# A change to a kernel

A Trainium2 kernel in Tile. Each change is traced through the code before it is run; then its result is given, and at the end why.

## The inputs

From the reference program:

~~~python
kernel_name = 'mk_prb_d1_jaxref_r4_5f4b47'
~~~

The reference program's inputs, by name, type and shape:

~~~text
L0_attn_x: float32 [4, 512, 512]
L0_attn_W_in: float32 [512, 512]
L0_attn_W_out: float32 [512, 512]
L0_attn_decay: float32 [512]
L0_attn_bias: float32 [512]
L0_ffn_wg_router: float32 [32, 512]
L0_ffn_w_gate: float32 [32, 512, 352]
L0_ffn_w_up: float32 [32, 512, 352]
L0_ffn_w_down: float32 [32, 352, 512]
L0_ffn_ws_gate: float32 [512, 704]
L0_ffn_ws_up: float32 [512, 704]
L0_ffn_ws_down: float32 [704, 512]
~~~

## The kernel

This version passes the check below.

~~~python
from contextlib import ExitStack
import concourse.bass as bass
import concourse.tile as tile
from concourse import mybir
from concourse._compat import with_exitstack
from concourse.bass import ds
from concourse.masks import make_identity
F32 = mybir.dt.float32
F32R = mybir.dt.float32r
F16 = mybir.dt.float16
I32 = mybir.dt.int32
U32 = mybir.dt.uint32
AF = mybir.ActivationFunctionType
ALU = mybir.AluOpType
AX = mybir.AxisListType
PSUM = bass.MemoryType.PSUM
DRAM = bass.MemoryType.DRAM
P = 128
T = 2048
D = 512
KD = 4
E = 32
F = 352
FS = 704
TOPK = 6
CAP = 768
NB = 4
TB = 512
NT = 16
NPAIR = NT * TOPK
FAST = [
    364, 366, 368, 370, 372, 374, 376, 378, 380, 382, 384, 384, 384, 384, 392, 392,
    396, 398, 400, 402, 406, 408, 412, 412, 418, 422, 426, 432, 438, 444, 454, 480,
]
OFF = [sum(FAST[:r]) for r in range(E)]
NROW = sum(FAST)
ABLK = 4
SLOW = 256
CAP2 = CAP - SLOW
SBLK = CAP2 // P
assert min(FAST) >= SLOW and max(FAST) <= ABLK * P and FAST == sorted(FAST)
MAIN = 384
FCH = [(0, 128), (128, 128), (256, 96)]
WA, WT, WD = KD * 512, KD * 192, 3 * D
@with_exitstack
def moe_attn_kernel(ctx, tc, x, wmoe, watt, wrt, decay, bias, ranks, out):
    nc = tc.nc
    dram = ctx.enter_context(tc.tile_pool(name="dram", bufs=1, space=DRAM))
    xn_d = dram.tile([T, D], F32, name="xn_d")
    xth_d = dram.tile([NB, P, KD * TB], F32, name="xth_d")
    xtl_d = dram.tile([NB, P, KD * TB], F32, name="xtl_d")
    base_d = dram.tile([T, D], F32, name="base_d")
    y_d = dram.tile([NROW, D], F32, name="y_d")
    y2_d = dram.tile([E * CAP2, D], F32, name="y2_d")
    const = ctx.enter_context(tc.tile_pool(name="const", bufs=1))
    psum = ctx.enter_context(tc.tile_pool(name="psum", bufs=1, space=PSUM))
    def bank(name, tag, bufs):
        return psum.tile([P, 512], F32, name=name, tag=tag, bufs=bufs)
    def const_iota(name, shape, pattern, mult, dt=F32):
        t = const.tile(shape, dt, name=name)
        nc.gpsimd.iota(
            t, pattern, base=0, channel_multiplier=mult,
            allow_small_or_imprecise_dtypes=True,
        )
        return t
    ident = const.tile([P, P], F32, name="ident")
    make_identity(nc, ident)
    iota_b = const_iota("iota_b", [P, P], [[1, P]], 0, F16)
    iota_e = const_iota("iota_e", [P, E], [[1, E]], 0)
    tokid = const_iota("tokid", [P, NT], [[P, NT]], 1)
    idx_tab = const.tile([P, E * ABLK], I32, name="idx_tab")
    order_i = const.tile([1, E], I32, name="order_i")
    over_i = const.tile([1, 1], I32, name="over_i")
    e6 = const.tile([P, NT, TOPK], F32, name="e6")
    pos6 = const.tile([P, NT, TOPK], F32, name="pos6")
    yrow = const.tile([P, NPAIR], I32, name="yrow")
    wk = const.tile([P, NPAIR], F32, name="wk")
    yrow2 = const.tile([P, NPAIR], I32, name="yrow2")
    wk2 = const.tile([P, NPAIR], F32, name="wk2")
    def split(hi, lo, src, hi_eng=None):
        (hi_eng or nc.scalar.copy)(hi, src)
        nc.vector.tensor_tensor(lo, src, hi.bitcast(F32), ALU.subtract)
    def mm3(ps, terms):
        seq = []
        for lh, ll, rh, rl in terms:
            seq += [(lh, rh), (lh, rl), (ll, rh)]
        for i, (l, r) in enumerate(seq):
            nc.tensor.matmul(ps, l, r, start=i == 0, stop=i == len(seq) - 1)
    sm = ctx.enter_context(tc.tile_pool(name="sm", bufs=1))
    ep = ctx.enter_context(tc.tile_pool(name="ep", bufs=1))
    def t8(name, tag, dt=F32R):
        n = WA * (2 if dt == F16 else 1)
        return ep.tile([P, n], dt, name=name, tag=tag, bufs=2)
    def t6(name, tag, dt=F32R, bufs=2):
        n = WD * (2 if dt == F16 else 1)
        return ep.tile([P, n], dt, name=name, tag=tag, bufs=bufs)
    def t2(name, tag, dt=F32, bufs=2):
        return ep.tile([P, 512], dt, name=name, tag=tag, bufs=bufs)
    def four(name, tag6, tag2, bufs2):
        a, b = t6(f"{name}a", tag6), t2(f"{name}b", tag2, F32R, bufs2)
        return [a[:, 0:512], a[:, 512:1024], a[:, 1024:1536], b], (a, b)
    wr_raw = t6("wr_raw", "dr", F32, 1)[:, 0 : KD * E].rearrange("p (k e) -> p k e", e=E)
    nc.sync.dma_start(wr_raw, wrt)
    wr2 = sm.tile([P, KD, 2 * E], F32R, name="wr2")
    split(wr2[:, :, 0:E], wr2[:, :, E : 2 * E], wr_raw)
    xth, xtl, xs = [], [], []
    for j in range(4):
        xj = t2(f"x{j}", "xe", bufs=6)
        nc.sync.dma_start(xj, x[ds(j * P, P), :])
        xs.append(xj)
    for i in range(4):
        xg = t6(f"xg{i}", ("dh", "dl")[i % 2], F32).rearrange("p (t d) -> p t d", t=3)
        j = 4 + 3 * i
        nc.sync.dma_start(xg, x[ds(j * P, 3 * P), :].rearrange("(t p) d -> p t d", p=P))
        xs += [xg[:, t] for t in range(3)]
    wh, wl = [], []
    for i in range(2):
        ra, rb = t6(f"wra{i}", "dr", F32, 1), t2(f"wrb{i}", "seg")
        nc.sync.dma_start(ra, watt[i][:, 0:1536])
        nc.sync.dma_start(rb, watt[i][:, 1536:2048])
        tags = ("hh", "s") if i == 0 else ("hl", "h")
        h, ht = four(f"wah{i}", *tags, 2)
        l, lt = four(f"wal{i}", *tags, 2)
        for hi, lo, src in zip(ht, lt, (ra, rb)):
            nc.scalar.copy(hi, src)
            nc.gpsimd.tensor_tensor(lo, src, hi.bitcast(F32), ALU.subtract)
        wh.append(h)
        wl.append(l)
    logits = sm.tile([P, NT, E], F32, name="logits")
    m8 = sm.tile([P, NT, 8], F32, name="m8")
    i8 = sm.tile([P, NT, 8], U32, name="i8")
    for b in range(NB):
        mv = sm.tile([P, 4, 2], F32, name=f"mv{b}", tag="mv", bufs=2)
        for t in range(4):
            j = 4 * b + t
            st = sm.tile([P, 6], F32, name=f"st{j}", tag="st", bufs=4)
            nc.vector.bn_stats(st, xs[j])
            nc.vector.bn_aggr(mv[:, t, :], st)
        ln = sm.tile([P, 6, 4], F32, name=f"ln{b}", tag="ln", bufs=2)
        ve, sd, r0, rr, rs, nb = (ln[:, i] for i in range(6))
        nc.vector.tensor_scalar(ve, mv[:, :, 1], 1e-5, None, ALU.add)
        nc.scalar.activation(sd, ve, AF.Sqrt)
        nc.vector.reciprocal(r0, sd)
        nc.vector.tensor_tensor(rr, r0, r0, ALU.mult)
        nc.vector.tensor_tensor(rr, rr, ve, ALU.mult)
        nc.vector.tensor_scalar(rr, rr, -0.5, 1.5, ALU.mult, ALU.add)
        nc.vector.tensor_tensor(rs, r0, rr, ALU.mult)
        nc.vector.scalar_tensor_tensor(nb, mv[:, :, 0], -1.0, rs, ALU.mult, ALU.mult)
        tags = ("xh", "xl") if b < 2 else ("gh", "gl")
        xh = t8(f"xh{b}", tags[0]).rearrange("p (k t) -> p k t", k=KD)
        xl = t8(f"xl{b}", tags[1]).rearrange("p (k t) -> p k t", k=KD)
        xth.append(xh)
        xtl.append(xl)
        lg = bank(f"lg{b}", "y", 2)
        for t in range(4):
            j = 4 * b + t
            xn = t2(f"xn{j}", ("ysb", "acc")[t % 2], bufs=3)
            nc.scalar.activation(
                xn, xs[j], AF.Identity, bias=nb[:, t : t + 1], scale=rs[:, t : t + 1]
            )
            nc.sync.dma_start(xn_d[ds(j * P, P), :], xn)
            ps = bank(f"pt{j}", *(("xt", 2), ("gu", 4))[t % 2])
            for k in range(KD):
                nc.tensor.transpose(
                    ps[:, k * P : (k + 1) * P], xn[:, k * P : (k + 1) * P], ident
                )
            psv = ps.rearrange("p (k t) -> p k t", k=KD)
            tt = slice(t * P, (t + 1) * P)
            split(xh[:, :, tt], xl[:, :, tt], psv)
            for k in range(KD):
                nc.tensor.matmul(
                    lg[:, t * 64 : t * 64 + 64], xh[:, k, tt], wr2[:, k, :],
                    start=k == 0, stop=False,
                )
                nc.tensor.matmul(
                    lg[:, t * 64 : t * 64 + E], xl[:, k, tt], wr2[:, k, 0:E],
                    start=False, stop=k == KD - 1,
                )
        nc.vector.tensor_reduce(
            logits[:, 4 * b : 4 * b + 4, :],
            lg[:, 0:256].rearrange("p (t h e) -> p t e h", t=4, h=2),
            AX.X,
            ALU.add,
        )
    iota_r = t8("iota_r", "gr", F16)[:, 0 : P * 24].rearrange("p (b c) -> p b c", c=24)
    nc.gpsimd.iota(
        iota_r, [[1, P], [0, 24]], base=0, channel_multiplier=0,
        allow_small_or_imprecise_dtypes=True,
    )
    tri_i = sm.tile([P, P], F32, name="tri_i")
    nc.gpsimd.iota(
        tri_i, [[1, P]], base=0, channel_multiplier=-1,
        allow_small_or_imprecise_dtypes=True,
    )
    tri = sm.tile([P, P], F16, name="tri")
    nc.vector.tensor_scalar(tri, tri_i, 0.0, None, ALU.is_gt)
    ones = sm.tile([P, P], F16, name="ones")
    nc.vector.memset(ones, 1.0)
    pcol = sm.tile([P, 1], I32, name="pcol")
    nc.gpsimd.iota(pcol, [[0, 1]], base=0, channel_multiplier=1)
    pei = sm.tile([P, 2], I32, name="pei")
    nc.vector.tensor_single_scalar(pei[:, 0:1], pcol, E - 1, ALU.bitwise_and)
    nc.vector.tensor_single_scalar(pei[:, 1:2], pcol, 5, ALU.logical_shift_right)
    pef = sm.tile([P, 2], F32, name="pef")
    nc.vector.tensor_copy(pef, pei)
    peh = sm.tile([P, 1], F16, name="peh")
    nc.vector.tensor_copy(peh, pei[:, 0:1])
    kc_r = sm.tile([E, 1], F32, name="kc_r")
    nc.sync.dma_start(kc_r, ranks)
    def t_sel(name):
        t = ep.tile([P, WT], F32, name=name, tag="tr", bufs=1)
        return t.rearrange("p (j k e) -> p j k e", k=TOPK, e=E)
    oh = t8("oh", "gr", F16)[:, 0 : NPAIR * E].rearrange(
        "p (j k e) -> p j k e", k=TOPK, e=E
    )
    mask = sm.tile([P, NT, E], F16, name="mask")
    tot = sm.tile([P, E], F16, name="tot")
    nc.vector.memset(tot, 0.0)
    tab_ps = bank("tab_ps", "gu", 4)
    for b in range(NB):
        bs_ = slice(4 * b, 4 * b + 4)
        for j in range(4 * b, 4 * b + 4):
            nc.vector.max(m8[:, j, :], logits[:, j, :])
            nc.vector.max_index(i8[:, j, :], m8[:, j, :], logits[:, j, :])
        nc.vector.tensor_copy(e6[:, bs_], i8[:, bs_, 0:TOPK])
        nc.vector.tensor_tensor(
            oh[:, bs_].rearrange("p j k e -> p (j k) e"),
            e6[:, bs_].rearrange("p j k -> p (j k)").unsqueeze(2).to_broadcast([P, 24, E]),
            iota_e.unsqueeze(1).to_broadcast([P, 24, E]),
            ALU.is_equal,
        )
        with nc.allow_low_precision("small integers"):
            nc.vector.tensor_reduce(
                mask[:, bs_], oh[:, bs_].rearrange("p j k e -> p j e k"), AX.X, ALU.add
            )
        pos_ps = bank(f"pos{b}", "y", 2)
        seq = [(slice(0, 4), ones, tot)]
        for t in range(4):
            seq.append((slice(t, t + 1), tri, mask[:, 4 * b + t]))
            if t < 3:
                seq.append((slice(t + 1, 4), ones, mask[:, 4 * b + t]))
        for i, (o, l, r) in enumerate(seq):
            n = o.stop - o.start
            nc.tensor.matmul(
                pos_ps[:, o.start * E : o.stop * E].rearrange("p (j e) -> p j e", e=E),
                l, r.unsqueeze(1).to_broadcast([P, n, E]),
                start=i == 0, stop=i == len(seq) - 1, skip_group_check=True,
            )
        with nc.allow_low_precision("small integers"):
            tb = sm.tile([P, E], F16, name=f"tb{b}", tag="tb", bufs=2)
            nc.vector.tensor_reduce(
                tb, mask[:, bs_].rearrange("p j e -> p e j"), AX.X, ALU.add
            )
            nc.vector.tensor_tensor(tot, tot, tb, ALU.add)
        sel = t_sel(f"sel{b}")
        nc.vector.tensor_tensor(
            sel, oh[:, bs_],
            pos_ps[:, 0 : 4 * E].rearrange("p (j e) -> p j e", e=E)
            .unsqueeze(2).to_broadcast([P, 4, TOPK, E]),
            ALU.mult,
        )
        nc.vector.tensor_reduce(
            pos6[:, bs_].rearrange("p j k -> p (j k)"),
            sel.rearrange("p j k e -> p (j k) e"), AX.X, ALU.add,
        )
        ci = sm.tile([P, 3, 24], I32, name=f"ci{b}", tag="ci", bufs=2)
        nc.vector.tensor_copy(ci[:, 0], pos6[:, bs_].rearrange("p j k -> p (j k)"))
        nc.vector.tensor_single_scalar(ci[:, 1], ci[:, 0], 7, ALU.logical_shift_right)
        nc.vector.tensor_single_scalar(ci[:, 2], ci[:, 0], P - 1, ALU.bitwise_and)
        cf = sm.tile([P, 24], F32, name=f"cf{b}", tag="cf", bufs=2)
        nc.vector.tensor_copy(cf, ci[:, 1])
        cab = sm.tile([P, 2, 24], F16, name=f"cab{b}", tag="cab", bufs=2)
        nc.vector.scalar_tensor_tensor(
            cab[:, 0], cf, float(E), e6[:, bs_].rearrange("p j k -> p (j k)"),
            ALU.mult, ALU.add,
        )
        nc.vector.tensor_copy(cab[:, 1], ci[:, 2])
        ohs, ohb = [], t6(f"ohb{b}", "dr", F16, 1).rearrange("p (c b) -> p c b", c=24)
        for i in range(2):
            o = t6(f"oh{i}_{b}", "g3", F16)[:, 0 : P * 24]
            o = o.rearrange("p (b c) -> p b c", c=24)
            nc.vector.tensor_tensor(
                o, iota_r, cab[:, i].unsqueeze(1).to_broadcast([P, P, 24]), ALU.is_equal
            )
            ohs.append(o)
        for t in range(4):
            j = 4 * b + t
            cs = slice(t * TOPK, (t + 1) * TOPK)
            nc.scalar.mul(
                ohb[:, cs], ohs[1].rearrange("p b c -> p c b")[:, cs], tokid[:, j : j + 1]
            )
            for k in range(TOPK):
                nc.tensor.matmul(
                    tab_ps[:, 0:P], ohs[0][:, :, t * TOPK + k], ohb[:, t * TOPK + k],
                    start=j == 0 and k == 0, stop=j == NT - 1 and k == TOPK - 1,
                )
    tabt = sm.tile([P, P], F16, name="tabt")
    nc.vector.tensor_copy(tabt, tab_ps[:, 0:P])
    tot4 = sm.tile([P, ABLK, E], F16, name="tot4")
    nc.vector.tensor_copy(tot4, tot.unsqueeze(1).to_broadcast([P, ABLK, E]))
    cnt_ps = bank("cnt_ps", "xt", 2)
    nc.tensor.matmul(
        cnt_ps[:, 0:2], tot4.rearrange("p a e -> p (a e)"), ones[:, 0:2],
        start=True, stop=False, skip_group_check=True,
    )
    nc.tensor.matmul(
        cnt_ps[:, E : 2 * E], ones, tot, start=False, stop=True, skip_group_check=True
    )
    key_c = sm.tile([P, 1], F32, name="key_c")
    nc.vector.scalar_tensor_tensor(
        key_c, pef[:, 0:1], 1.0 / 64, cnt_ps[:, 0:1], ALU.mult, ALU.add
    )
    key_f = sm.tile([P, E], F32, name="key_f")
    nc.vector.scalar_tensor_tensor(
        key_f, iota_e, 1.0 / 64, cnt_ps[:, E : 2 * E], ALU.mult, ALU.add
    )
    less = sm.tile([P, E], F32, name="less")
    nc.vector.tensor_scalar(less, key_f, key_c, None, ALU.is_lt)
    rank_c = sm.tile([P, 1], F32, name="rank_c")
    nc.vector.tensor_reduce(rank_c, less, AX.X, ALU.add)
    more = sm.tile([P, E], F16, name="more")
    nc.vector.tensor_scalar(more, key_f, key_c, None, ALU.is_gt)
    pc = sm.tile([P, 1], F32, name="pc")
    nc.vector.scalar_tensor_tensor(
        pc, rank_c, float(ABLK), pef[:, 1:2], ALU.mult, ALU.add
    )
    perm = sm.tile([P, P], F16, name="perm")
    nc.vector.tensor_scalar(perm, iota_b, pc, None, ALU.is_equal)
    rt_ps = bank("rt_ps", "xt", 2)
    nc.tensor.matmul(
        rt_ps[:, 0:P], tabt, perm, start=True, stop=False, skip_group_check=True
    )
    nc.tensor.matmul(
        rt_ps[0:E, P : P + E], peh[0:E].to_broadcast([E, E]), perm[0:E, 0:P:ABLK],
        start=False, stop=False, skip_group_check=True,
    )
    nc.tensor.matmul(
        rt_ps[:, P + E : P + 2 * E], ones[0:E], more[0:E],
        start=False, stop=True, skip_group_check=True,
    )
    nc.vector.tensor_copy(order_i, rt_ps[0:1, P : P + E])
    nc.vector.tensor_copy(idx_tab, rt_ps[:, 0:P])
    r_of = sm.tile([E, E], F32, name="r_of")
    nc.vector.tensor_scalar(
        r_of, rt_ps[0:E, P + E : P + 2 * E], pef[0:E, 0:1], None, ALU.is_equal
    )
    kc_ps = bank("kc_ps", "xt", 2)
    nc.tensor.matmul(
        kc_ps[:, 0:E], kc_r.to_broadcast([E, P]), r_of, start=True, stop=True
    )
    kc = sm.tile([P, E], F32, name="kc")
    nc.vector.tensor_copy(kc, kc_ps[:, 0:E])
    oc_i = sm.tile([1, 2, E], I32, name="oc_i")
    nc.vector.tensor_copy(oc_i[:, 0], kc[0:1])
    nc.vector.tensor_single_scalar(oc_i[:, 1], oc_i[:, 0], 511, ALU.bitwise_and)
    oc_f = sm.tile([1, E], F32, name="oc_f")
    nc.vector.tensor_copy(oc_f, oc_i[:, 1])
    over = sm.tile([1, E], F32, name="over")
    nc.vector.tensor_tensor(over, cnt_ps[0:1, E : 2 * E], oc_f, ALU.is_gt)
    over1 = sm.tile([1, 1], F32, name="over1")
    nc.vector.tensor_reduce(over1, over, AX.X, ALU.max)
    nc.vector.tensor_copy(over_i, over1)
    kc6 = sm.tile([P, NPAIR], F32, name="kc6")
    for b in range(NB):
        bs_ = slice(4 * b, 4 * b + 4)
        sel = t_sel(f"selk{b}")
        nc.gpsimd.tensor_tensor(
            sel.rearrange("p j k e -> p (j k) e"),
            oh[:, bs_].rearrange("p j k e -> p (j k) e"),
            kc.unsqueeze(1).to_broadcast([P, 24, E]),
            ALU.mult,
        )
        nc.vector.tensor_reduce(
            kc6[:, 24 * b : 24 * b + 24],
            sel.rearrange("p j k e -> p (j k) e"), AX.X, ALU.add,
        )
    oc6 = ep.tile([P, 512], I32, name="oc6", tag="seg", bufs=2)[:, 0 : 3 * NPAIR].rearrange("p (i c) -> p i c", i=3)
    nc.vector.tensor_copy(oc6[:, 0], kc6)
    nc.vector.tensor_single_scalar(oc6[:, 1], oc6[:, 0], 9, ALU.logical_shift_right)
    nc.vector.tensor_single_scalar(oc6[:, 2], oc6[:, 0], 511, ALU.bitwise_and)
    of6 = t2("of6", "seg")[:, 0 : 2 * NPAIR].rearrange("p (i c) -> p i c", i=2)
    nc.vector.tensor_copy(of6, oc6[:, 1:3])
    pos, exp6 = (t.rearrange("p j k -> p (j k)") for t in (pos6, e6))
    in1 = sm.tile([P, NPAIR], F32, name="in1")
    nc.vector.tensor_tensor(in1, pos, of6[:, 1], ALU.is_lt)
    in2 = sm.tile([P, NPAIR], F32, name="in2")
    nc.vector.scalar_tensor_tensor(in2, pos, float(CAP), in1, ALU.is_lt, ALU.subtract)
    stp = sm.tile([P, NPAIR], F32, name="stp")
    nc.vector.tensor_tensor(stp, pos, in1, ALU.mult)
    nc.vector.tensor_tensor(yrow, of6[:, 0], stp, ALU.add)
    nc.vector.scalar_tensor_tensor(stp, pos, float(SLOW), in2, ALU.subtract, ALU.mult)
    nc.vector.scalar_tensor_tensor(yrow2, exp6, float(CAP2), stp, ALU.mult, ALU.add)
    sh_l = t2("sh_l", "seg").rearrange("p (j e) -> p j e", e=E)
    nc.vector.tensor_tensor(
        sh_l, logits, m8[:, :, 0:1].to_broadcast([P, NT, E]), ALU.subtract
    )
    ex = sh_l
    nc.scalar.activation(ex, sh_l, AF.Exp)
    zs = sm.tile([P, NT], F32, name="zs")
    nc.vector.tensor_reduce(zs, ex, AX.X, ALU.add)
    nc.vector.reciprocal(zs, zs)
    s6 = sm.tile([P, NT, TOPK], F32, name="s6")
    nc.vector.tensor_tensor(
        s6, m8[:, :, 0:TOPK], m8[:, :, 0:1].to_broadcast([P, NT, TOPK]), ALU.subtract
    )
    nc.scalar.activation(s6, s6, AF.Exp)
    nc.vector.tensor_tensor(
        s6, s6, zs.unsqueeze(2).to_broadcast([P, NT, TOPK]), ALU.mult
    )
    ws = sm.tile([P, NT], F32, name="ws")
    nc.vector.tensor_reduce(ws, s6, AX.X, ALU.add)
    nc.vector.tensor_scalar(ws, ws, 1e-20, None, ALU.add)
    nc.vector.reciprocal(ws, ws)
    nc.vector.tensor_tensor(
        s6, s6, ws.unsqueeze(2).to_broadcast([P, NT, TOPK]), ALU.mult
    )
    for w, i in ((wk, in1), (wk2, in2)):
        nc.vector.tensor_tensor(w, s6.rearrange("p j k -> p (j k)"), i, ALU.mult)
    dec = sm.tile([P, KD], F32, name="dec")
    nc.sync.dma_start(dec, decay)
    dsg = sm.tile([P, KD], F32, name="dsg")
    nc.scalar.activation(dsg, dec, AF.Sigmoid)
    dsg1 = sm.tile([P, KD], F32, name="dsg1")
    nc.vector.tensor_scalar(dsg1, dsg, -1.0, 1.0, ALU.mult, ALU.add)
    bias_b = sm.tile([P, D], F32, name="bias_b")
    nc.sync.dma_start(bias_b, bias.to_broadcast([P, D]))
    for b in range(NB):
        sth, _ = four(f"sth{b}", "dh", "ysb", 3)
        stl, _ = four(f"stl{b}", "dl", "xe", 6)
        for ec in range(KD):
            es = slice(ec * P, (ec + 1) * P)
            ps = bank(f"pin{b}{ec}", "gu", 4)
            mm3(ps, [
                (wh[0][k][:, es], wl[0][k][:, es], xth[b][:, k, :], xtl[b][:, k, :])
                for k in range(KD)
            ])
            st = t2(f"seg{b}{ec}", "seg", bufs=2)
            nc.scalar.mul(st, ps, dsg1[:, ec : ec + 1])
            nc.vector.tensor_tensor_scan(
                st, dsg[:, ec : ec + 1].to_broadcast([P, TB]), st, 0.0, ALU.mult, ALU.add
            )
            nc.scalar.copy(sth[ec], st)
            nc.gpsimd.tensor_tensor(stl[ec], st, sth[ec].bitcast(F32), ALU.subtract)
        for h, d in ((xth, xth_d), (xtl, xtl_d)):
            nc.sync.dma_start(d[b], h[b].rearrange("p k t -> p (k t)").bitcast(F32))
        for t in range(4):
            j = 4 * b + t
            ts_ = slice(t * P, (t + 1) * P)
            xb = t2(f"xb{j}", "acc", bufs=3)
            nc.sync.dma_start(xb, x[ds(j * P, P), :])
            nc.gpsimd.tensor_tensor(xb, xb, bias_b, ALU.add)
            ps = bank(f"po{j}", "y", 2)
            mm3(ps, [(sth[k][:, ts_], stl[k][:, ts_], wh[1][k], wl[1][k]) for k in range(KD)])
            nc.vector.tensor_tensor(xb, ps, xb, ALU.add)
            nc.sync.dma_start(base_d[ds(j * P, P), :], xb)
    def load_raw(r):
        if r < E:
            reg = nc.sync.value_load(order_i[0:1, r : r + 1], min_val=0, max_val=E - 1)
            src = wmoe[ds(reg, 1), :, :].rearrange("o p f -> (o p) f")
        else:
            src = wmoe[r]
        ar = t8(f"ar{r}", "gr", F32)
        tr = ep.tile([P, WT], F32, name=f"tr{r}", tag="tr", bufs=1)
        dr = t6(f"dr{r}", "dr", F32, 1)
        nc.sync.dma_start(ar, src[:, 0:WA])
        nc.sync.dma_start(tr, src[:, WA : WA + WT])
        nc.sync.dma_start(dr, src[:, WA + WT :])
        return ar, tr, dr
    def split_main(r, ar, dr):
        gh, gl = t8(f"gh{r}", "gh"), t8(f"gl{r}", "gl")
        for i in range(2):
            s = slice(i * WA // 2, (i + 1) * WA // 2)
            split(gh[:, s], gl[:, s], ar[:, s])
        dh, dl = t6(f"dh{r}", "dh"), t6(f"dl{r}", "dl")
        for i in range(2):
            s = slice(i * WD // 2, (i + 1) * WD // 2)
            split(dh[:, s], dl[:, s], dr[:, s])
        return gh, gl, dh, dl
    def load_expert(r):
        ar, tr, dr = load_raw(r)
        gh, gl, dh, dl = split_main(r, ar, dr)
        g3 = t6(f"g3_{r}", "g3")
        v = g3.rearrange("p (k c m) -> p k c m", k=KD, c=3)
        tv = tr.rearrange("p (k w m) -> p k w m", k=KD, w=2)
        nc.scalar.copy(v[:, :, 0:3:2, 0:96], tv)
        nc.vector.tensor_tensor(
            v[:, :, 1, 0:96], tv[:, :, 0], v[:, :, 0, 0:96].bitcast(F32), ALU.subtract
        )
        nc.vector.tensor_tensor(
            v[:, :, :, 96:128],
            tv[:, :, 1].rearrange("p k (c m) -> p k c m", c=3),
            v[:, :, 2, 0:96].bitcast(F32).rearrange("p k (c m) -> p k c m", c=3),
            ALU.subtract,
        )
        return (
            gh.rearrange("p (k f) -> p k f", k=KD), gl.rearrange("p (k f) -> p k f", k=KD),
            v, dh.rearrange("p (c d) -> p c d", c=3), dl.rearrange("p (c d) -> p c d", c=3),
        )
    def blocks(r):
        n = FAST[r]
        return [(a * P, min(P, n - a * P)) for a in range((n + P - 1) // P)]
    def gather(r):
        xe = []
        for a, (s0, m) in enumerate(blocks(r)):
            xg = t2(f"xe{r}_{a}", "xe", bufs=6)
            c = r * ABLK + a
            nc.gpsimd.indirect_dma_start(
                out=xg[:m], out_offset=None, in_=xn_d[:, :],
                in_offset=bass.IndirectOffsetOnAxis(ap=idx_tab[:m, c : c + 1], axis=0),
                bounds_check=T - 1, oob_is_err=False,
            )
            xe.append(xg)
        return xe
    def turn(r, xe):
        n = FAST[r]
        xh = t8(f"exh{r}", "xh").rearrange("p (k t) -> p k t", k=KD)
        xl = t8(f"exl{r}", "xl").rearrange("p (k t) -> p k t", k=KD)
        for k in range(KD):
            ps = bank(f"ext{r}_{k}", "xt", 2)
            for (s0, m), xg in zip(blocks(r), xe):
                nc.tensor.transpose(
                    ps[:, s0 : s0 + m], xg[:m, k * P : (k + 1) * P], ident[:m, :m]
                )
            split(xh[:, k, :n], xl[:, k, :n], ps[:, :n])
        return xh, xl
    htail = [const.tile([P, 3, P], F32R, name=f"htail{i}") for i in range(2)]
    for h in htail:
        nc.vector.memset(h.bitcast(F32), 0.0)
    def has_tail(n):
        return MAIN < n <= MAIN + 64
    def expert_up(r, w, xt):
        n = FAST[r]
        gh, gl, g3, _, _ = w
        xh, xl = xt
        hh = t6(f"hh{r}", "hh").rearrange("p (c t) -> p c t", c=3)
        hl = t6(f"hl{r}", "hl").rearrange("p (c t) -> p c t", c=3)
        ht = htail[r % 2]
        nm = MAIN if has_tail(n) else n
        for c, (f0, fm) in enumerate(FCH):
            s = t2(f"s{r}_{c}", "s")[:fm, :n]
            h = t2(f"h{r}_{c}", "h")
            if c < 2:
                ps = []
                for i in range(2):
                    p_ = bank(f"eg{r}_{c}_{i}", "gu", 4)
                    fs = slice(i * 256 + f0, i * 256 + f0 + P)
                    mm3(p_[:, :n], [
                        (gh[:, k, fs], gl[:, k, fs], xh[:, k, :n], xl[:, k, :n])
                        for k in range(KD)
                    ])
                    ps.append(p_[:, :n])
                nc.scalar.activation(s, ps[0], AF.Silu)
                h = h[:, :n]
                nc.vector.tensor_tensor(h, s, ps[1], ALU.mult)
            else:
                ps = []
                for i in range(3):
                    p_ = bank(f"eg{r}_{c}_{i}", "gu", 4)[:, :n]
                    for k in range(KD):
                        nc.tensor.matmul(
                            p_, g3[:, k, i], xh[:, k, :n],
                            start=k == 0, stop=i == 1 and k == KD - 1,
                        )
                        if i != 1:
                            nc.tensor.matmul(
                                p_, g3[:, k, i], xl[:, k, :n], start=False, stop=k == KD - 1
                            )
                    ps.append(p_)
                nc.scalar.copy(h[0:32, :n], ps[0][96:128])
                nc.scalar.copy(s, ps[1][0:96])
                nc.vector.tensor_tensor(s, s, ps[0][0:96], ALU.add)
                nc.scalar.copy(h[32:64, :n], ps[1][96:128])
                nc.scalar.activation(s, s, AF.Silu)
                nc.scalar.copy(h[64:96, :n], ps[2][96:128])
                h = h[0:96, :n]
                nc.vector.tensor_tensor(h, h, ps[2][0:96], ALU.add)
                nc.vector.tensor_tensor(h, h, s, ALU.mult)
            split(hh[:fm, c, :nm], hl[:fm, c, :nm], h[:, :nm])
            if nm < n:
                split(ht[:fm, c, : n - nm], ht[:fm, c, 64 : 64 + n - nm], h[:, nm:n])
        return hh, hl, ht
    def expert_down(r, w, hs):
        n = FAST[r]
        dh, dl = w[3:]
        hh, hl, ht = hs
        for a, (s0, m) in enumerate(blocks(r)):
            ps = bank(f"ey{r}_{a}", "y", 2)
            ysb = t2(f"ysb{r}_{a}", "ysb", bufs=3)
            if s0 == MAIN and has_tail(n):
                i = 0
                for c, (f0, fm) in enumerate(FCH):
                    for d in (dh, dl):
                        nc.tensor.matmul(
                            ps, ht[:fm, c], d[:fm, c], start=i == 0, stop=i == 5
                        )
                        i += 1
                nc.scalar.copy(ysb[:m], ps[64 : 64 + m])
                nc.vector.tensor_tensor(ysb[:m], ysb[:m], ps[:m], ALU.add)
            else:
                sl = slice(s0, s0 + m)
                mm3(ps[:m], [
                    (hh[:fm, c, sl], hl[:fm, c, sl], dh[:fm, c], dl[:fm, c])
                    for c, (f0, fm) in enumerate(FCH)
                ])
                nc.scalar.copy(ysb[:m], ps[:m])
            nc.scalar.dma_start(y_d[ds(OFF[r] + s0, m), :], ysb[:m])
    ws, xes, xts = {}, {}, {}
    for r in range(2):
        xes[r] = gather(r)
        ws[r] = load_expert(r)
        if r == 0:
            xts[r] = turn(r, xes[r])
    for r in range(E):
        hs = expert_up(r, ws[r], xts[r])
        if r + 1 < E:
            xts[r + 1] = turn(r + 1, xes[r + 1])
        if r + 2 < E:
            xes[r + 2] = gather(r + 2)
            ws[r + 2] = load_expert(r + 2)
        expert_down(r, ws[r], hs)
    gsh, gsl = t6("gsh", "g3"), t6("gsl", "g3")
    sw = []
    for i in range(2):
        ar, tr, dr = load_raw(E + i)
        sw.append(split_main(E + i, ar, dr))
        s = slice(i * WT, (i + 1) * WT)
        split(gsh[:, s], gsl[:, s], tr)
    def ws_gu(i, k, f):
        q = (11 * k + f) * P
        if q < 2 * WA:
            return sw[q // WA][i][:, q % WA : q % WA + P]
        return (gsh, gsl)[i][:, q - 2 * WA : q - 2 * WA + P]
    def ws_d(i, c):
        return sw[c // 3][2 + i][:, c % 3 * D : (c % 3 + 1) * D]
    for b in range(NB):
        xh, xl = (
            t8(f"s{n}{b}", n).rearrange("p (k t) -> p k t", k=KD) for n in ("xh", "xl")
        )
        nc.sync.dma_start(xh.rearrange("p k t -> p (k t)").bitcast(F32), xth_d[b])
        nc.sync.dma_start(xl.rearrange("p k t -> p (k t)").bitcast(F32), xtl_d[b])
        hhs, hls = (
            [t6(f"s{n}{b}_{i}", n).rearrange("p (c t) -> p c t", c=3) for i in range(2)]
            for n in ("hh", "hl")
        )
        def shared_mm(name, f):
            ps = bank(name, "gu", 4)
            mm3(ps, [(ws_gu(0, k, f), ws_gu(1, k, f), xh[:, k], xl[:, k]) for k in range(KD)])
            return ps
        for c in range(5):
            pg = shared_mm(f"sg{b}_{c}", c)
            pu = shared_mm(f"su{b}_{c}", 5 + c)
            s, h = t2(f"ss{b}_{c}", "s"), t2(f"sh{b}_{c}", "h")
            nc.scalar.activation(s, pg, AF.Silu)
            nc.vector.tensor_tensor(h, s, pu, ALU.mult)
            split(hhs[c // 3][:, c % 3], hls[c // 3][:, c % 3], h)
        ps = shared_mm(f"sgu{b}", 10)
        H = slice(64, 128)
        s, h = t2(f"ss{b}_5", "s"), t2(f"sh{b}_5", "h")
        nc.scalar.activation(s[H], ps[0:64], AF.Silu)
        nc.vector.tensor_tensor(h[H], s[H], ps[H], ALU.mult)
        hst, hsl = hhs[1][:, 2], hls[1][:, 2]
        nc.scalar.copy(hst[0:64], h[H])
        nc.scalar.copy(hsl[H], h[H])
        nc.vector.tensor_tensor(hst[H], h[H], hsl[H].bitcast(F32), ALU.subtract)
        for t in range(4):
            j = 4 * b + t
            sl = slice(t * P, (t + 1) * P)
            acc = t2(f"acc{j}", "acc", bufs=3)
            nc.sync.dma_start(acc, base_d[ds(j * P, P), :])
            for k in range(TOPK):
                c = j * TOPK + k
                yg = t2(f"yg{c}", "xe", bufs=6)
                nc.gpsimd.indirect_dma_start(
                    out=yg, out_offset=None, in_=y_d[:, :],
                    in_offset=bass.IndirectOffsetOnAxis(ap=yrow[:, c : c + 1], axis=0),
                    bounds_check=NROW - 1, oob_is_err=False,
                )
                nc.vector.scalar_tensor_tensor(
                    acc, yg, wk[:, c : c + 1], acc, ALU.mult, ALU.add
                )
            ps = bank(f"sy{j}", "y", 2)
            seq = []
            for c in range(5):
                hh_, hl_ = hhs[c // 3][:, c % 3, sl], hls[c // 3][:, c % 3, sl]
                seq += [(hh_, ws_d(0, c)), (hh_, ws_d(1, c)), (hl_, ws_d(0, c))]
            seq += [(hst[:, sl], ws_d(0, 5)), (hst[0:64, sl], ws_d(1, 5)[0:64])]
            for i, (l, rr_) in enumerate(seq):
                nc.tensor.matmul(ps, l, rr_, start=i == 0, stop=i == len(seq) - 1)
            osb = t2(f"osb{j}", "ysb", bufs=3)
            nc.vector.tensor_tensor(osb, ps, acc, ALU.add)
            nc.scalar.dma_start(out[ds(j * P, P), :], osb)
    with tc.tile_pool(name="gp", bufs=1) as gp:
        flag = nc.values_load(over_i[0:1, 0:1], min_val=0, max_val=1)
        with tc.If(flag > 0):
            pi = ep.tile([P, 512], I32, name="pi", tag="seg", bufs=2)[:, 0 : 3 * NPAIR].rearrange("p (i c) -> p i c", i=3)
            nc.vector.tensor_copy(pi[:, 0], pos6.rearrange("p j k -> p (j k)"))
            nc.vector.tensor_single_scalar(pi[:, 1], pi[:, 0], 7, ALU.logical_shift_right)
            nc.vector.tensor_single_scalar(pi[:, 2], pi[:, 0], P - 1, ALU.bitwise_and)
            pf = t2("pf", "seg")[:, 0 : 2 * NPAIR].rearrange("p (i c) -> p i c", i=2)
            nc.vector.tensor_copy(pf, pi[:, 1:3])
            nc.vector.tensor_scalar(
                pf[:, 0], pf[:, 0], float(SLOW // P), float(E), ALU.subtract, ALU.mult
            )
            nc.vector.tensor_tensor(
                pf[:, 0], pf[:, 0], e6.rearrange("p j k -> p (j k)"), ALU.add
            )
            tab2_ps = bank("tab2_ps", "y", 2)
            for c in range(NPAIR):
                j = c // TOPK
                oa = gp.tile([P, SBLK * E], F16, name=f"goa{c}", tag="goa")
                nc.vector.tensor_scalar(
                    oa, iota_b[:, 0 : SBLK * E], pf[:, 0, c : c + 1], tokid[:, j : j + 1],
                    ALU.is_equal, ALU.mult,
                )
                ob = gp.tile([P, P], F16, name=f"gob{c}", tag="gob")
                nc.vector.tensor_scalar(
                    ob, iota_b, pf[:, 1, c : c + 1], None, ALU.is_equal
                )
                nc.tensor.matmul(
                    tab2_ps[:, 0 : SBLK * E], ob, oa, start=c == 0, stop=c == NPAIR - 1
                )
            tab2 = gp.tile([P, SBLK * E], I32, name="tab2")
            nc.vector.tensor_copy(tab2, tab2_ps[:, 0 : SBLK * E])
            with tc.For_i(0, E) as r:
                src = wmoe[ds(r, 1), :, :].rearrange("o p f -> (o p) f")
                gw = ep.tile([P, WA], F32, name="gw", tag="gr", bufs=2)
                nc.sync.dma_start(gw, src[:, 0:WA])
                tw = ep.tile([P, WT], F32, name="tw", tag="tr", bufs=1)
                nc.sync.dma_start(tw, src[:, WA : WA + WT])
                gw = gw.rearrange("p (k f) -> p k f", k=KD)
                tw = tw.rearrange("p (k f) -> p k f", k=KD)
                dw = ep.tile([P, WD], F32, name="dw", tag="dr", bufs=1)
                nc.sync.dma_start(dw, src[:, WA + WT :])
                dw = dw.rearrange("p (c d) -> p c d", c=3)
                for a in range(SBLK):
                    ix = gp.tile([P, 1], I32, name=f"ix{a}", tag="ix")
                    nc.vector.tensor_copy(ix, tab2[:, ds(r + a * E, 1)])
                    xg = t2(f"gx{a}", "xe", bufs=6)
                    nc.gpsimd.indirect_dma_start(
                        out=xg, out_offset=None, in_=xn_d[:, :],
                        in_offset=bass.IndirectOffsetOnAxis(ap=ix[:, 0:1], axis=0),
                        bounds_check=T - 1, oob_is_err=False,
                    )
                    ps = bank(f"gxt{a}", "xt", 2)
                    for k in range(KD):
                        ks = slice(k * P, (k + 1) * P)
                        nc.tensor.transpose(ps[:, ks], xg[:, ks], ident)
                    xt = t2(f"gxs{a}", "acc", bufs=3).rearrange("p (k t) -> p k t", k=KD)
                    nc.vector.tensor_copy(xt.rearrange("p k t -> p (k t)"), ps)
                    h = t2(f"gh{a}", "h").rearrange("p (c t) -> p c t", t=P)
                    for c, (f0, fm) in enumerate(FCH):
                        pgu = []
                        for w in range(2):
                            pw = bank(f"gg{a}_{c}_{w}", "gu", 4)
                            for k in range(KD):
                                nc.tensor.matmul(
                                    pw[:fm, :P],
                                    gw[:, k, w * 256 + f0 : w * 256 + f0 + fm]
                                    if c < 2
                                    else tw[:, k, w * 96 : w * 96 + 96],
                                    xt[:, k, :],
                                    start=k == 0, stop=k == KD - 1,
                                )
                            pgu.append(pw)
                        s = t2(f"gs{a}_{c}", "xe", bufs=6)[:, :P]
                        nc.scalar.activation(s[:fm], pgu[0][:fm, :P], AF.Silu)
                        nc.vector.tensor_tensor(
                            h[:fm, c, :], s[:fm], pgu[1][:fm, :P], ALU.mult
                        )
                    py = bank(f"gy{a}", "y", 2)
                    for c, (f0, fm) in enumerate(FCH):
                        nc.tensor.matmul(
                            py, h[:fm, c, :], dw[:fm, c, :], start=c == 0, stop=c == 2
                        )
                    ysb = t2(f"gysb{a}", "xe", bufs=6)
                    nc.scalar.copy(ysb, py)
                    nc.sync.dma_start(
                        y2_d[ds(r * CAP2 + a * P, P), :], ysb
                    )
            for j in range(NT):
                acc = t2(f"gacc{j}", "acc", bufs=3)
                nc.sync.dma_start(acc, out[ds(j * P, P), :])
                for k in range(TOPK):
                    c = j * TOPK + k
                    yg = t2(f"gyg{c}", "xe", bufs=6)
                    nc.gpsimd.indirect_dma_start(
                        out=yg, out_offset=None, in_=y2_d[:, :],
                        in_offset=bass.IndirectOffsetOnAxis(ap=yrow2[:, c : c + 1], axis=0),
                        bounds_check=E * CAP2 - 1, oob_is_err=False,
                    )
                    nc.vector.scalar_tensor_tensor(
                        acc, yg, wk2[:, c : c + 1], acc, ALU.mult, ALU.add
                    )
                nc.sync.dma_start(out[ds(j * P, P), :], acc)
def kernel(**inputs):
    import numpy as np
    import concourse.bacc as bacc
    from concourse.bass_utils import run_bass_kernel_spmd
    g = {k: np.asarray(v) for k, v in inputs.items()}
    def rows(a, n):
        return a.reshape(*a.shape[:-2], n, P, a.shape[-1]).swapaxes(-3, -2)
    wmoe = np.zeros((E + 2, P, WA + WT + WD), np.float32)
    wg, wu, wd = g["L0_ffn_w_gate"], g["L0_ffn_w_up"], g["L0_ffn_w_down"]
    for c0, f in ((0, slice(0, 256)), (WA, slice(256, F))):
        w = rows(np.concatenate([wg[:, :, f], wu[:, :, f]], -1), KD).reshape(E, P, -1)
        wmoe[:E, :, c0 : c0 + w.shape[-1]] = w
    dn = np.zeros((E, P, 3, D), np.float32)
    for c, (f0, fm) in enumerate(FCH):
        dn[:, :fm, c] = wd[:, f0 : f0 + fm]
    wmoe[:E, :, WA + WT :] = dn.reshape(E, P, WD)
    sg, su, sd = g["L0_ffn_ws_gate"], g["L0_ffn_ws_up"], g["L0_ffn_ws_down"]
    sgu = rows(np.concatenate([sg[:, :640], su[:, :640], sg[:, 640:], su[:, 640:]], -1), KD)
    sgu = sgu.reshape(P, 2 * (WA + WT))
    for i in range(2):
        wmoe[E + i, :, :WA] = sgu[:, i * WA : (i + 1) * WA]
        wmoe[E + i, :, WA : WA + WT] = sgu[:, 2 * WA + i * WT : 2 * WA + (i + 1) * WT]
    sdn = wmoe[E:, :, WA + WT :].reshape(2, P, 3, D)
    sdn[0] = rows(sd[:384], 3)
    sdn[1, :, :2] = rows(sd[384:640], 2)
    sdn[1, :64, 2] = sd[640:]
    sdn[1, 64:, 2] = sd[640:]
    wmoe[E:, :, WA + WT :] = sdn.reshape(2, P, WD)
    arrays = {
        "x": np.ascontiguousarray(g["L0_attn_x"].reshape(T, D)),
        "wmoe": wmoe,
        "watt": np.ascontiguousarray(
            np.stack([rows(g["L0_attn_W_in"].T, KD), rows(g["L0_attn_W_out"].T, KD)]).reshape(2, P, KD * D)
        ),
        "wrt": np.ascontiguousarray(rows(g["L0_ffn_wg_router"].T, KD)),
        "decay": np.ascontiguousarray(g["L0_attn_decay"].reshape(KD, P).T),
        "bias": np.ascontiguousarray(g["L0_attn_bias"].reshape(1, D)),
        "ranks": np.array([[512 * o + n] for o, n in zip(OFF, FAST)], np.float32),
    }
    nc = bacc.Bacc("TRN2", target_bir_lowering=False, num_devices=1)
    args = [
        nc.dram_tensor(n, a.shape, mybir.dt.from_np(a.dtype), kind="ExternalInput").ap()
        for n, a in arrays.items()
    ]
    out = nc.dram_tensor("out", (T, D), F32, kind="ExternalOutput").ap()
    with tile.TileContext(nc) as tc:
        moe_attn_kernel(tc, *args, out)
    r = run_bass_kernel_spmd(nc, [arrays], core_ids=[0])
    return r.results[0]["out"].reshape(4, 512, 512)
~~~

## The check

Each version is built for the chip and then run in the instruction-level simulator with its race detector on. The run must end, and the outputs must be finite and agree with the reference within bounds. A version can fail by a data race, a semaphore race, a deadlock, NaN or inf, wrong values, a read of memory that it has not written, or a refusal by the build. The simulator fills memory that was never written with NaN and refuses most reads of bytes that still belong to an earlier tile. Tile gives a tile its slot at its first write; tiles of one tag take their slots in the order in which the code first writes them, while other ready work may be reordered; a deadlock over slots is found when the kernel is built.

## Change 1, to the kernel above

~~~diff
--- before.py
+++ after.py
@@ -159,7 +159,7 @@
                 xn, xs[j], AF.Identity, bias=nb[:, t : t + 1], scale=rs[:, t : t + 1]
             )
             nc.sync.dma_start(xn_d[ds(j * P, P), :], xn)
-            ps = bank(f"pt{j}", *(("xt", 2), ("gu", 4))[t % 2])
+            ps = bank(f"pt{j}", "xt", 2)
             for k in range(KD):
                 nc.tensor.transpose(
                     ps[:, k * P : (k + 1) * P], xn[:, k * P : (k + 1) * P], ident
@@ -207,16 +207,17 @@
     nc.vector.tensor_copy(peh, pei[:, 0:1])
     kc_r = sm.tile([E, 1], F32, name="kc_r")
     nc.sync.dma_start(kc_r, ranks)
+    def t_tr(name, dt=F32):
+        return ep.tile([P, WT], dt, name=name, tag="tr", bufs=1)
     def t_sel(name):
-        t = ep.tile([P, WT], F32, name=name, tag="tr", bufs=1)
-        return t.rearrange("p (j k e) -> p j k e", k=TOPK, e=E)
+        return t_tr(name).rearrange("p (j k e) -> p j k e", k=TOPK, e=E)
     oh = t8("oh", "gr", F16)[:, 0 : NPAIR * E].rearrange(
         "p (j k e) -> p j k e", k=TOPK, e=E
     )
     mask = sm.tile([P, NT, E], F16, name="mask")
     tot = sm.tile([P, E], F16, name="tot")
     nc.vector.memset(tot, 0.0)
-    tab_ps = bank("tab_ps", "gu", 4)
+    tab_ps = bank("tab_ps", "y", 2)
     for b in range(NB):
         bs_ = slice(4 * b, 4 * b + 4)
         for j in range(4 * b, 4 * b + 4):
@@ -374,11 +375,12 @@
             kc6[:, 24 * b : 24 * b + 24],
             sel.rearrange("p j k e -> p (j k) e"), AX.X, ALU.add,
         )
-    oc6 = ep.tile([P, 512], I32, name="oc6", tag="seg", bufs=2)[:, 0 : 3 * NPAIR].rearrange("p (i c) -> p i c", i=3)
+    oc6_t = t_tr("oc6")
+    oc6 = oc6_t[:, 0 : 3 * NPAIR].bitcast(I32).rearrange("p (i c) -> p i c", i=3)
     nc.vector.tensor_copy(oc6[:, 0], kc6)
     nc.vector.tensor_single_scalar(oc6[:, 1], oc6[:, 0], 9, ALU.logical_shift_right)
     nc.vector.tensor_single_scalar(oc6[:, 2], oc6[:, 0], 511, ALU.bitwise_and)
-    of6 = t2("of6", "seg")[:, 0 : 2 * NPAIR].rearrange("p (i c) -> p i c", i=2)
+    of6 = oc6_t[:, 3 * NPAIR : 5 * NPAIR].rearrange("p (i c) -> p i c", i=2)
     nc.vector.tensor_copy(of6, oc6[:, 1:3])
     pos, exp6 = (t.rearrange("p j k -> p (j k)") for t in (pos6, e6))
     in1 = sm.tile([P, NPAIR], F32, name="in1")
@@ -390,7 +392,7 @@
     nc.vector.tensor_tensor(yrow, of6[:, 0], stp, ALU.add)
     nc.vector.scalar_tensor_tensor(stp, pos, float(SLOW), in2, ALU.subtract, ALU.mult)
     nc.vector.scalar_tensor_tensor(yrow2, exp6, float(CAP2), stp, ALU.mult, ALU.add)
-    sh_l = t2("sh_l", "seg").rearrange("p (j e) -> p j e", e=E)
+    sh_l = t_tr("sh_l")[:, 0 : NT * E].rearrange("p (j e) -> p j e", e=E)
     nc.vector.tensor_tensor(
         sh_l, logits, m8[:, :, 0:1].to_broadcast([P, NT, E]), ALU.subtract
     )
@@ -425,7 +427,7 @@
     bias_b = sm.tile([P, D], F32, name="bias_b")
     nc.sync.dma_start(bias_b, bias.to_broadcast([P, D]))
     for b in range(NB):
-        sth, _ = four(f"sth{b}", "dh", "ysb", 3)
+        sth, _ = four(f"sth{b}", "dh", "xe", 6)
         stl, _ = four(f"stl{b}", "dl", "xe", 6)
         for ec in range(KD):
             es = slice(ec * P, (ec + 1) * P)
@@ -449,7 +451,7 @@
             xb = t2(f"xb{j}", "acc", bufs=3)
             nc.sync.dma_start(xb, x[ds(j * P, P), :])
             nc.gpsimd.tensor_tensor(xb, xb, bias_b, ALU.add)
-            ps = bank(f"po{j}", "y", 2)
+            ps = bank(f"po{j}", "gu", 4)
             mm3(ps, [(sth[k][:, ts_], stl[k][:, ts_], wh[1][k], wl[1][k]) for k in range(KD)])
             nc.vector.tensor_tensor(xb, ps, xb, ALU.add)
             nc.sync.dma_start(base_d[ds(j * P, P), :], xb)
~~~

### Trace

1. Hunks in order.
 - Hunk 1: every `pt{j}` bank takes tag "xt" (2 bufs). Odd t used "gu" (4) before.
 - Hunk 2: new helper `t_tr`, `[P, WT]` on tag "tr" (1 buf). `t_sel` goes through it with an unchanged shape and tag.
 - Hunk 3: `tab_ps` moves from "gu" to "y" (2 bufs), where `lg{b}` and `pos{b}` also live.
 - Hunk 4: `oc6` and `of6` become two parts of one F32 "tr" tile, with `oc6` bitcast to I32. They were two "seg" tiles.
 - Hunk 5: `sh_l` moves from "seg" to "tr".
 - Hunk 6: the fourth chunk of `sth{b}` moves from "ysb" (3) to "xe" (6), beside that of `stl{b}`.
 - Hunk 7: `po{j}` moves from "y" to "gu".

2. Space. PSUM tags remain y 2 + xt 2 + gu 4 = 8 banks of 2 KiB, all eight the chip has. In SBUF no tag gains a buffer. "tr" is 768 F32 = 3072 bytes both before and after, and "seg", "ysb" and "xe" keep tile size 512 and their buf counts, with other users keeping each alive. The space total does not grow.

3. Hunk 1: can two "xt" banks stall the transposes? For j=0, four transposes write columns 0:512 of one bank, then `split(xh[:, :, tt], xl[:, :, tt], psv)` reads it twice. No later instruction reads `pt0`. j=1 takes the other bank. j=2 waits for the two reads of j=0, which need only `xh0` and `xl0`. Token tile 15 behaves the same. `cnt_ps` follows in "xt" after `pt15`, when both banks can be released. Neither reader of `pt{j}` needs a later bank, so no cycle arises.

4. Hunk 3: first writes in "y" run lg0, lg1, lg2, lg3, pos0, tab_ps, pos1, pos2, pos3. The first `tab_ps` matmul is at b=0, j=0, k=0, after the pos0 sequence. Say lg2 is in bank A and lg3 in bank B. pos0 takes A once the `logits` reduce of b=2 is done, and `tab_ps` takes B after the reduce of b=3. Those reduces depend on nothing in routing.

5. Continuing to pos1: `tab_ps` holds B until `nc.vector.tensor_copy(tabt, tab_ps[:, 0:P])` after the loop. Does pos1 find a bank? pos0 is last read by the `sel` multiply of b=0, so A is free. pos2 takes A after the `sel` multiply of b=1, and pos3 after that of b=2. A strict round robin would send pos2 to B, whose release needs the b=3 matmuls, which need pos3: a deadlock. Tile is described as taking a slot from the free pool, however, so pos2 may take A again. This is the sharpest point of the change. It closes on the free-pool allocation.

6. Accumulation in `tab_ps`: `start=j == 0 and k == 0` clears written bits in its own bank only, since the Trainium skill's PSUM page puts the zero region at one bank times the written quadrants. The interleaved pos1 to pos3 groups also start with a clearing matmul, but in bank A. Sums in B across 96 matmuls stay intact. Columns 0:128 are all written before `tabt` reads them.

7. Hunk 4, bounds and types. NPAIR = 96, so `oc6` covers 0:288 and `of6` covers 288:480 of 768 columns. The halves are disjoint. `bitcast(I32)` keeps 4-byte elements, and `i=3` and `i=2` each give 96 columns. The writes are `oc6[:, 0]` from `kc6`, then `oc6[:, 1]` and `oc6[:, 2]` from it, then `of6` from `oc6[:, 1:3]`. Each read byte has a writer. Shifts and masks run on I32 views as before, and the copy converts I32 to F32. Source and destination do not overlap, so the 2-port overlap hazard does not arise.

8. Hunk 4, slot order in "tr": sel0..3, selk0..3, oc6, sh_l, tr0. `selk3` is released by the reduce into `kc6[:, 72:96]`, and `oc6[:, 0]` is written from `kc6` afterwards. The single buffer suffices.

9. Hunk 5: does `sh_l` overwrite live data? The last reads of `of6` are `in1` (`of6[:, 1]`) and `yrow` (`of6[:, 0]`). `yrow2` reads `exp6` and `stp` only. Both reads stand in the code ahead of the first `sh_l` write, so the release of `oc6_t` needs nothing from `sh_l`. The view is 16·32 = 512 columns, fully written by the subtract. `ex` is the same view, with its last read in the `zs` reduce. `tr0` follows by DMA, and its wait on that reduce depends on no sync-queue DMA standing behind it.

10. Would the sync queue tie a knot there? `load_raw(0)` comes after `dec`, `bias_b` and the base transfers in code order. `ex` depends on `logits` and `m8` only, neither of which needs expert weights. The wait can be met.

11. Hunk 6: "xe" order is x0..x3, sth0b, stl0b, sth1b, stl1b, and so on, then three gathers for r=0 and three for r=1. At b=0 six tiles fill six slots with x0..x3 still live. b=1 reuses slots freed by `xn` of token tiles 0..3. b=3 needs two, with the b=1 pair released by its `po` matmuls. The gathers need all six only after the `po` groups, which never wait on a gather. `sth[3]` is F32R and written by `nc.scalar.copy(sth[ec], st)` before the matmul, over all 512 columns.

12. Hunk 7: "gu" order per b is pin×4, po×4. A pin bank is freed by `nc.scalar.mul(st, ps, ...)`. A po bank is freed by `nc.vector.tensor_tensor(xb, ps, xb, ALU.add)`. po0 needs sth and stl from all four pins, and those do not wait for po0. pin10 then takes any freed bank. After po15 the next user is `eg0`. `xb` uses "acc", whose earlier tiles are odd-t `xn`, freed by store and transposes now in "xt".

13. Earlier overlap: pin00 no longer follows any pt or tab tile in "gu", so attention may begin during routing. It needs seg (freed by the `wrb` splits), dh and dl (freed by `xn` reads of xg0..3), and `dsg1`. None of these holds a resource routing waits on: "y", "tr", "g3", "dr" and "gr" are not taken by attention. Same-bank accesses by two engines stay serialised by the tile dependencies.

14. Weighing: bounds, types, clears and releases all close. The riskiest new access is the first write of pos2 while `tab_ps` holds one of two "y" banks. It is closed by pos1's last read, the `sel` multiply, together with allocation from the free pool. No wrong value or unordered access was found, and the forecast is a pass.

Verdict before the run: it passes the check (chance of passing: 88 in 100).

### Result

The version passed the check.

## Why change 1 passed

A near version deadlocked:

~~~text
DeadlockException: Deadlock detected!
Tile of6_891 (needed by I-892, InstTensorCopy from kernel.py::383) is waiting for a slot of tag 'tr' of pool 'ep' (bufs=1); all of that tag's slots are held by oc6_887.
Tile acc3_9050 (needed by I-9051, InstDMACopy from kernel.py::670) is waiting for a slot of tag 'acc' of pool 'ep' (bufs=3); all of that tag's slots are held by acc0_8891, acc1_8944, acc2_8997.
Tile exh2_1953 (needed by I-1959, InstTensorCopy from kernel.py::81) is waiting for a slot of tag 'xh' of pool 'ep' (bufs=2); all of that tag's slots are held by exh0_1574, exh1_1744.
[cut]
~~~

From that version to this one:

~~~diff
--- before.py
+++ after.py
@@ -376,9 +376,10 @@
             sel.rearrange("p j k e -> p (j k) e"), AX.X, ALU.add,
         )
-    oc6 = t_tr("oc6", I32)[:, 0 : 3 * NPAIR].rearrange("p (i c) -> p i c", i=3)
+    oc6_t = t_tr("oc6")
+    oc6 = oc6_t[:, 0 : 3 * NPAIR].bitcast(I32).rearrange("p (i c) -> p i c", i=3)
     nc.vector.tensor_copy(oc6[:, 0], kc6)
     nc.vector.tensor_single_scalar(oc6[:, 1], oc6[:, 0], 9, ALU.logical_shift_right)
     nc.vector.tensor_single_scalar(oc6[:, 2], oc6[:, 0], 511, ALU.bitwise_and)
-    of6 = t_tr("of6")[:, 0 : 2 * NPAIR].rearrange("p (i c) -> p i c", i=2)
+    of6 = oc6_t[:, 3 * NPAIR : 5 * NPAIR].rearrange("p (i c) -> p i c", i=2)
     nc.vector.tensor_copy(of6, oc6[:, 1:3])
     pos, exp6 = (t.rearrange("p j k -> p (j k)") for t in (pos6, e6))
~~~

With `bufs=1`, the riskiest place is `nc.vector.tensor_copy(of6, oc6[:, 1:3])`: one instruction reads one buffer and writes the other. In this version both are parts of one tile from `oc6_t = t_tr("oc6")`. `oc6` takes columns 0:288 and `of6` takes columns 288:480 of 768, so the copy needs no second slot. The `bitcast(I32)` lets integers and floats share that tile.

The near version called `t_tr("oc6", I32)` and `t_tr("of6")`. `of6` needed the only "tr" slot at its first write, the copy. `oc6` could release that slot only after its last reader, the same copy. The message states this: `of6_891`, needed by the `InstTensorCopy` I-892, waits for tag 'tr' held by `oc6_887`. Its 'acc' and 'xh' lines are likely consequences, but the message does not say so.

The rule comes from Tile's slot handling and the message: an instruction cannot both end one tile's life and open another in the same single slot. `sh_l` may take "tr" next, because `of6` is last read for `in1` and `yrow`, before its first write. The original kernel kept `oc6` and `of6` on "seg" with `bufs=2`, which protected them.

On a chip. No chip run of this version is shown, and a pass in the simulator leaves that open.

The trace in hindsight. The forecast was right. Steps 7 to 9 close the real risk: one tile, disjoint columns, and last reads before `sh_l`. They do not spell out that separate tiles would deadlock.

Step 11 is false twice. "with x0..x3 still live": `pin00` reads all of `xth[0]`, which needs xn0 to xn3, so x0 to x3 are already read when `sth0b` is written. "b=3 needs two, with the b=1 pair released": in first-write order, six slots hold x0..x3 and the b=0 pair, the b=1 and b=2 pairs reuse the x slots, and b=3 needs the b=0 pair's slots.

Step 5 leaned on free-pool allocation for pos2. The pass settles that this build finds no slot deadlock there.

To carry over. When scratch tiles move to a tag with `bufs=1`, check each instruction that reads one of them and first writes another. They need separate slots or one shared tile, with disjoint parts or the same view written in place as `ex` is over `sh_l`, and the release of the old tile must need nothing from the next tile's first write.
